# A change to a kernel

A Trainium2 kernel in raw Bass. Each change is traced through the code before it is run; then its result is given, and at the end why.

## The inputs

From the reference program:

~~~python
kernel_name = 'mk_conv_seq_d1_conv_nchw512_b19259'
_drawn_inputs = setup_inputs
def setup_inputs(seed: int = 0):
    np.random.seed(seed)
    _w = jnp.asarray
    def _rec_inputs():
        import jax
        import jax.numpy as jnp
        _gk = jax.random.key(seed)
        x = 7.22e-05 + 1 * jax.random.normal(jax.random.fold_in(_gk, 1), (16, 512, 32, 32), jnp.float32)
        return x
    x = _rec_inputs()
    def _L0_conv_setup():
        import jax, jax.numpy as jnp
        import numpy as np
        C = 512
        NUM_HEADS = 8
        HEAD_DIM = C // NUM_HEADS
        GROUPS = 32
        EPS = 1e-05
        def _group_norm(x, w, b):
            N, Cc, H, W = x.shape
            xg = x.reshape(N, GROUPS, Cc // GROUPS, H, W)
            mean = xg.mean(axis=(2, 3, 4), keepdims=True)
            var = xg.var(axis=(2, 3, 4), keepdims=True)
            xg = (xg - mean) * jax.lax.rsqrt(var + EPS)
            return xg.reshape(N, Cc, H, W) * w[None, :, None, None] + b[None, :, None, None]
        key = jax.random.key(seed)
        ks = jax.random.split(key, 7)
        N, H, W = (16, 32, 32)
        x = jax.random.normal(ks[0], (N, C, H, W), dtype=jnp.float32)
        norm_w = jax.random.normal(ks[1], (C,), dtype=jnp.float32) * 0.02 + 1.0
        norm_b = jax.random.normal(ks[2], (C,), dtype=jnp.float32) * 0.02
        qkv_w = jax.random.normal(ks[3], (3 * C, C), dtype=jnp.float32) * (1.0 / np.sqrt(C))
        qkv_b = jax.random.normal(ks[4], (3 * C,), dtype=jnp.float32) * 0.02
        proj_w = jax.random.normal(ks[5], (C, C), dtype=jnp.float32) * (1.0 / np.sqrt(C))
        proj_b = jax.random.normal(ks[6], (C,), dtype=jnp.float32) * 0.02
        return {'x': x, 'norm_w': norm_w, 'norm_b': norm_b, 'qkv_w': qkv_w, 'qkv_b': qkv_b, 'proj_w': proj_w, 'proj_b': proj_b}
    _L0_conv_all = _L0_conv_setup()
    _L0_conv_in = {k: v for k, v in _L0_conv_all.items() if k in ('norm_w', 'norm_b', 'qkv_w', 'qkv_b', 'proj_w', 'proj_b', )}
    del _L0_conv_all
    return {
        "x": x,
        "L0_conv_norm_w": _L0_conv_in["norm_w"],
        "L0_conv_norm_b": _L0_conv_in["norm_b"],
        "L0_conv_qkv_w": _L0_conv_in["qkv_w"],
        "L0_conv_qkv_b": _L0_conv_in["qkv_b"],
        "L0_conv_proj_w": _L0_conv_in["proj_w"],
        "L0_conv_proj_b": _L0_conv_in["proj_b"],
    }
def setup_inputs(seed=0):
    import zlib
    import numpy as np
    out = dict(_drawn_inputs(seed))
    spreads = {}
    factors = {'L0_conv_norm_w': 8.0,
     'L0_conv_qkv_b': 2.894,
     'L0_conv_proj_b': 21.776,
     'L0_conv_norm_b': 2.891}
    for name, (base, spread) in spreads.items():
        noise = np.random.default_rng([zlib.crc32(name.encode()), seed]).standard_normal(out[name].shape)
        drawn = base * np.exp(spread * noise) if base else spread * noise
        out[name] = jnp.asarray(drawn.astype(out[name].dtype))
    for name, factor in factors.items():
        out[name] = (out[name] * factor).astype(out[name].dtype)
    return out
~~~

## The kernel

This version passes the check below. Parts that the changes do not touch are left out, as marked.

~~~python
from contextlib import ExitStack
import concourse.bass as bass
from concourse import mybir
N_IMG, C, S = 16, 512, 1024
HEADS, D = 8, 64
P128 = 128
KT = C // P128
PAIRS = HEADS // 2
ST = S // P128
TILES = 2 * ST
GRP = 8
GW = 256
HALF = 512
# ... lines 14 to 31 stand in the diff
def qkv_at(q, has_next):
    j = found(QKV_SLOTS, q)
    return None if j is None or (j >= 18 and not has_next) else (j // CHUNKS + 1, j % CHUNKS)
# ... lines 35 to 41 stand in the diff
        if (j := qkv_at(q, has_next)) is not None and j[1] % 2 == 0:
            out.append(("qkv", j[0], j[1] // 2))
        if (c := proj_at(q, has_prev)) is not None and c % 2 == 0:
# ... lines 45 to 51 left out
def build(nc, x, wqkvT, bqkv, wpT, bp, gnw, gnb, ident_in, avg_in, out):
# ... lines 53 to 58 left out
    with ExitStack() as ctx:
        def sb(name, shape, dt=fp32):
            return ctx.enter_context(nc.sbuf_tensor(name, shape, dt))
        def sem(name):
            return ctx.enter_context(nc.semaphore(name))
# ... lines 64 to 66 left out
        Q = sb("Q", [P128, 2, 2, S], f32r)
        K = sb("K", [P128, 2, 2, 2, S], f32r)
        V = sb("V", [P128, 2, ST, 2, 2 * D], f32r)
# ... lines 70 to 72 left out
        a_hi = sb("a_hi", [P128, KT, S], f32r)
        a_lo = sb("a_lo", [P128, KT, S], f32r)
        x_t = sb("x_t", [P128, 2, S])
# ... lines 76 to 81 stand in the diff
        avg = sb("avg", [P128, P128])
        b_qkv = sb("b_qkv", [P128, 3 * PAIRS])
        b_p = sb("b_p", [P128, KT])
# ... lines 85 to 88 left out
        rcp = sb("rcp", [P128, TILES])
        rT = sb("rT", [TILES, P128])
        bn6 = sb("bn6", [P128, KT, 2, 6])
        gsum = sb("gsum", [P128, KT])
        gdev4 = sb("gdev4", [P128, KT, 4])
        gmean = sb("gmean", [P128, KT])
        gdev = sb("gdev", [P128, KT])
        gvar = sb("gvar", [P128, KT])
        grs = sb("grs", [P128, KT])
        m_half = sb("m_half", [P128, KT])
        gn_a = sb("gn_a", [P128, KT])
        gn_c = sb("gn_c", [P128, KT])
        ps_s = ctx.enter_context(nc.psum_tensor("ps_s", [P128, 2, S], fp32))
        ps_t = ctx.enter_context(nc.psum_tensor("ps_t", [P128, S], fp32))
        ps_o = ctx.enter_context(nc.psum_tensor("ps_o", [P128, HALF], fp32))
        ps_f = ctx.enter_context(nc.psum_tensor("ps_f", [P128, HALF], fp32))
# ... lines 105 to 108 left out
        vtrans_done = sem("vtrans_done")
        proj_done = sem("proj_done")
        rtrans_done = sem("rtrans_done")
# ... lines 112 to 118 stand in the diff
        h_hi_done = sem("h_hi_done")
# ... lines 120 to 126 stand in the diff
        rcopy_done = sem("rcopy_done")
        stat_done = sem("stat_done")
        gn_read = sem("gn_read")
        gn_done = sem("gn_done")
        h32_done = sem("h32_done")
        res_done = sem("res_done")
        w_lo_done = sem("w_lo_done")
# ... lines 134 to 139 stand in the diff
        half_set = sem("half_set")
        const_in = sem("const_in")
        w_raw_in = [sem(f"w_raw_in{i}") for i in range(4)]
# ... lines 143 to 148 stand in the diff
        res_in = [sem(f"res_in{i}") for i in range(RES)]
        res_out = [sem(f"res_out{i}") for i in range(RES)]
        block = ctx.enter_context(nc.Block())
        def over_images(eng, body):
            body(0, False, True)
            with eng.Fori(1, LAST) as n:
                body(n, True, True)
            body(LAST, True, False)
# ... lines 157 to 163 stand in the diff
            else:
                eng.wait_ge(proj_done, (n - 1) * PROJ + 2 * (kind[1] + 1))
        @block.sync
        def _(sp):
            sp.dma_start(ident[:], ident_in).then_inc(const_in, 16)
            sp.dma_start(avg[:], avg_in).then_inc(const_in, 16)
            sp.dma_start(b_qkv[:], bqkv).then_inc(const_in, 16)
            sp.dma_start(b_p[:], bp).then_inc(const_in, 16)
            sp.dma_start(gn_w[:], gnw).then_inc(const_in, 16)
            sp.dma_start(gn_b[:], gnb).then_inc(const_in, 16)
            def load_x(m, use):
                k, s = use % KT, use % 2
                if use in (0, 1):
                    if not (isinstance(m, int) and m == 0):
                        sp.wait_ge(h_lo_done, KT * m - 1 + use)
                elif use < 6:
                    sp.wait_ge(stat_done, KT * m + use - 1)
                else:
                    sp.wait_ge(h_lo_done, KT * m + use - 5)
                sp.dma_start(x_t[:, s, :], x[m, k * P128:(k + 1) * P128, :]).then_inc(x_in[s], 16)
            def load_w_raw(b):
# ... lines 185 to 190 left out
                if b >= 4:
                    sp.wait_ge(w_lo_done, b - 3)
                dst = prob[:, (b % 4) // 2, (b % 2) * HALF:(b % 2 + 1) * HALF]
                sp.dma_start(dst.rearrange("p (k o) -> p k o", k=KT),
                             src.rearrange("(k p) o -> p k o", p=P128)).then_inc(w_raw_in[b % 4], 16)
            def store_w(b):
                sp.wait_ge(w_hi_done, b + 1)
                sp.wait_ge(w_lo_done, b + 1)
                sp.dma_start(w_scr[b], w_stage(b).bitcast(fp32)).then_inc(w_stored[b % WSTAGE], 16)
# ... lines 200 to 209 stand in the diff
                sp.wait_ge(r_out, (P + 1) * 16)
                if not (isinstance(P, int) and P == 0):
                    sp.wait_ge(mul_done, P)
                sp.dma_start(R[0:D, :], r_scr[par, 0:1, :].broadcast_to((D, S))).then_inc(r_in, 16)
                sp.dma_start(R[D:P128, :], r_scr[par, 1:2, :].broadcast_to((D, S))).then_inc(r_in, 16)
            def res_use(m, c):
                return c % RES, m * (PROJ // RES) + c // RES + 1
            def load_res(m, c):
                s, uses = res_use(m, c)
                if not (isinstance(m, int) and m == 0 and c < RES):
                    sp.wait_ge(res_out[s], (uses - 1) * 16)
                mt, half = c // 2, c % 2
                sp.dma_start(res[:, s, :], x[m, mt * P128:(mt + 1) * P128, half * HALF:(half + 1) * HALF]
                             ).then_inc(res_in[s], 16)
            def store_res(m, c):
                s, _ = res_use(m, c)
                mt, half = c // 2, c % 2
                sp.wait_ge(res_done, m * PROJ + c + 1)
# ... lines 228 to 241 left out
            for s in range(WSTAGE):
                sp.wait_ge(w_stored[s], 16 * (3 * PAIRS + KT) // WSTAGE)
            for b in range(3):
# ... lines 245 to 252 stand in the diff
            def body(n, has_prev, has_next):
                blocks = block_list(has_prev, has_next)
                following = ([("qkv", 1, 0), ("qkv", 1, 1)] if has_next else [("proj", 0), ("proj", 1)])
                blocks_from = blocks + following
                def load_after(local):
# ... lines 258 to 263 left out
                    else:
                        slot = (16 * N_IMG - 4 + nxt - len(blocks)) % WRING
                    load_w(w_block(blocks_from[nxt]), slot)
# ... lines 267 to 283 stand in the diff
                            load_x(n + 1, k)
                        if (k := found(X_SLOTS, q)) is not None:
                            load_x(n + 1, KT + k)
            over_images(sp, body)
            spread_r(PAIRS * N_IMG - 1, 1)
            for c in range(RES):
                load_res(LAST, c)
            for m in range(WRING, KT):
                block_freed(sp, LAST + 1, ("proj", m - WRING))
                load_w(3 * PAIRS + m, (16 * N_IMG - 4 + m) % WRING)
            for c in range(PROJ):
                store_res(LAST, c)
                if c + RES < PROJ:
                    load_res(LAST, c + RES)
            for s in range(RES):
# ... lines 299 to 304 stand in the diff
                    pe.wait_ge(*fill_free[0])
                fill_free[0] = freed_by
            def three_passes(w, hi, lo, cols):
                steps = [(k, wh, mov) for k in range(KT) for wh, mov in ((0, hi), (0, lo), (1, hi))]
                for j, (k, wh, mov) in enumerate(steps):
                    last = nc.tensor.matmul(ps_f[:], w_ring[:, w, wh, k, :], mov[:, k, cols],
                                            start=(j == 0), stop=(j == len(steps) - 1))
                return last
            def qkv_chunk(P, c, ring, loads):
# ... lines 314 to 320 stand in the diff
                pe.wait_ge(h_lo_done, (m + 1) * KT)
            def proj_chunk(m, c, ring, loads):
                if c == 0:
                    pe.wait_ge(a_hi_done, (m + 1) * PAIRS)
                    pe.wait_ge(a_lo_done, (m + 1) * PAIRS)
                if c % 2 == 0:
                    pe.wait_ge(w_in[ring], loads * 16)
                half = c % 2
                take_fill_bank((res_done, m * PROJ + c + 1))
# ... lines 330 to 356 stand in the diff
                        last = nc.tensor.matmul(ps_s[:, i % 2, half * HALF:(half + 1) * HALF],
                                                Q[:, par, hd, t * P128:(t + 1) * P128],
                                                K[:, par, hd, hl, half * HALF:(half + 1) * HALF],
                                                start=(hl == 0), stop=(hl == 1))
                last.then_inc(scores_done, 1)
# ... lines 362 to 368 stand in the diff
                    for j, pt in enumerate((pt_hi, pt_lo)):
                        last = nc.tensor.matmul(ps_o[:, 0:GW], V[:, par, t, g // 4, :], pt[:, g % 2, t, :],
                                                start=(t == 0 and j == 0), stop=(t == ST - 1 and j == 1))
# ... lines 372 to 424 stand in the diff
        @block.scalar
        def _(act):
            def exp_tile(P, par, i):
                act.wait_ge(max_done, P * TILES + i + 1)
                if i == 0 and not (isinstance(P, int) and P < 2):
                    act.wait_ge(rcp_done, P - 1)
                nc.scalar.activation(prob[:, i % 2, :], ps_s[:, i % 2, :], ACT.Exp, bias=nmax[:, i % 2:i % 2 + 1],
                                     accum_out=rsum[:, par, i:i + 1]).then_inc(exp_done, 1)
            def pt_hi_tile(P, i):
                act.wait_ge(ptrans_done, P * TILES + i + 1)
                g = i // 2
                if i % 2 == 0 and (g >= 2 or not (isinstance(P, int) and P == 0)):
# ... lines 437 to 458 stand in the diff
                    nc.scalar.copy(o_tmp[0:D, :], ps_o[D:P128, 0:GW]).then_inc(o_copy_done, 1)
                else:
                    nc.scalar.copy(o_tmp[D:P128, :], ps_o[0:D, 0:GW]).then_inc(o_copy_done, 1)
            def a_hi_pair(P, p):
                act.wait_ge(mul_done, P + 1)
                if p == 0 and not (isinstance(P, int) and P == 0):
                    act.wait_ge(proj_done, P * 2)
                nc.scalar.copy(a_hi[:, p, :], U[:, p, :]).then_inc(a_hi_done, 1)
            def h_hi_tile(m, k):
                act.wait_ge(h32_done, m * KT + k + 1)
                if k == 0 and not (isinstance(m, int) and m == 0):
                    act.wait_ge(qkv_done, m * PAIRS * CHUNKS)
                nc.scalar.copy(h_hi[:, k, :], x_t[:, k % 2, :]).then_inc(h_hi_done, 1)
            act.wait_ge(const_in, 96)
            for b in range(3 * PAIRS + KT):
# ... lines 474 to 478 left out
                nc.scalar.mul(w_stage(b)[:, 0:HALF], src,
                              SCALE if is_q else 1.0).then_inc(w_hi_done, 1)
            for k in range(KT):
# ... lines 482 to 489 stand in the diff
                    p, i = q // TILES, q % TILES
                    P = n * PAIRS + p
                    if i + 1 < TILES:
                        exp_tile(P, p % 2, i + 1)
# ... lines 494 to 514 stand in the diff
        def _(dve):
            def as32(ap):
                return ap.bitcast(fp32)
            def max_tile(P, i):
                dve.wait_ge(scores_done, P * TILES + i + 1)
                nc.vector.tensor_reduce(nmax[:, i % 2:i % 2 + 1], ps_s[:, i % 2, :], AX, ALU.max,
                                        negate=True).then_inc(max_done, 1)
            def pt_lo_tile(P, i):
                dve.wait_ge(pt_hi_done, P * TILES + i + 1)
                g = i // 2
# ... lines 525 to 548 stand in the diff
                if g == 0 and not (isinstance(P, int) and P < PAIRS):
                    dve.wait_ge(a_lo_done, P - PAIRS + 1)
                own = slice(0, D) if g // 4 == 0 else slice(D, P128)
                nc.vector.tensor_tensor(U[own, p, (g % 4) * GW:(g % 4 + 1) * GW], ps_o[own, 0:GW], o_tmp[own, :],
                                        ALU.add).then_inc(o_add_done, 1)
            def recip(P, par):
                dve.wait_ge(exp_done, (P + 1) * TILES)
                if not (isinstance(P, int) and P == 0):
                    dve.wait_ge(rtrans_done, P)
                nc.vector.reciprocal(rcp[:], rsum[:, par, :]).then_inc(rcp_done, 1)
            def r_copy(P):
# ... lines 560 to 566 stand in the diff
                ins.then_inc(dve_step, 1)
                dve.wait_ge(dve_step, m * per + steps[0])
            GN_LINKS = 3 + 7
            def stats_tile(m, k):
                dve.wait_ge(x_in[k % 2], 16 * (m * KT + k // 2 + 1))
                for half in range(2):
                    ins = nc.vector.bn_stats(bn6[:, k, half, :], x_t[:, k % 2, half * HALF:(half + 1) * HALF])
                ins.then_inc(stat_done, 1)
            parts = bn6[:].rearrange("p k h (e f) -> p (k h e) f", f=3)
            means = parts[:, :, 1].rearrange("p (k e) -> p k e", e=4)
            def channel_means(m):
                dve.wait_ge(stat_done, (m + 1) * KT)
                nc.vector.tensor_reduce(gsum[:], means, AX, ALU.add).then_inc(gn_done, 1)
# ... lines 580 to 586 stand in the diff
                flat = gdev4[:].rearrange("p k e -> p (k e)")
                link(nc.vector.tensor_tensor(flat, flat, flat, ALU.mult), m, GN_LINKS)
                link(nc.vector.scalar_tensor_tensor(out=flat, in0=parts[:, :, 2], scalar=4.0 / S, in1=flat,
                                                    op0=ALU.mult, op1=ALU.add), m, GN_LINKS)
# ... lines 591 to 597 stand in the diff
                link(nc.vector.tensor_tensor(gvar[:], gvar[:], grs[:], ALU.mult), m, GN_LINKS)
                link(nc.vector.tensor_scalar(gvar[:], gvar[:], -0.5, 1.5, ALU.mult, ALU.add), m, GN_LINKS)
# ... lines 600 to 603 left out
            def h32_tile(m, k):
                dve.wait_ge(x_in[k % 2], 16 * (m * KT + 2 + k // 2 + 1))
                nc.vector.tensor_scalar(x_t[:, k % 2, :], x_t[:, k % 2, :], gn_a[:, k:k + 1], gn_c[:, k:k + 1],
                                        ALU.mult, ALU.add).then_inc(h32_done, 1)
            def proj_out(m, c):
                dve.wait_ge(proj_done, m * PROJ + c + 1)
                dve.wait_ge(res_in[c % RES], 16 * (m * (PROJ // RES) + c // RES + 1))
                nc.vector.scalar_tensor_tensor(out=res[:, c % RES, :], in0=ps_f[:], scalar=b_p[:, c // 2:c // 2 + 1],
                                               in1=res[:, c % RES, :], op0=ALU.add, op1=ALU.add).then_inc(res_done, 1)
            dve.wait_ge(const_in, 96)
            for p in range(PAIRS):
                last = nc.vector.tensor_scalar(b_qkv[:, 3 * p:3 * p + 1], b_qkv[:, 3 * p:3 * p + 1], SCALE, None, ALU.mult)
            last.then_inc(bias_done, 1)
            def w_lo(b):
                dve.wait_ge(w_hi_done, b + 1)
                src = prob[:, (b % 4) // 2, (b % 2) * HALF:(b % 2 + 1) * HALF]
                hi, lo = w_stage(b)[:, 0:HALF], w_stage(b)[:, HALF:]
                is_q = b < 3 * PAIRS and b % 3 == 0
                nc.vector.scalar_tensor_tensor(out=lo, in0=src, scalar=SCALE if is_q else 1.0, in1=as32(hi),
                                               op0=ALU.mult, op1=ALU.subtract).then_inc(w_lo_done, 1)
            for b in range(3 * PAIRS + KT):
# ... lines 625 to 627 left out
                if b == 10:
                    channel_means(0)
                    deviations(0)
                    group_variance(0)
# ... lines 632 to 684 stand in the diff
        def _(pool):
            def h_lo_tile(m, k):
# ... lines 687 to 723 stand in the diff
def kernel(x, L0_conv_norm_w, L0_conv_norm_b, L0_conv_qkv_w, L0_conv_qkv_b, L0_conv_proj_w, L0_conv_proj_b):
    import numpy as np
# ... lines 726 to 747 left out
~~~

## The check

Each version is built for the chip and then run in the instruction-level simulator with its race detector on. The run must end, and the outputs must be finite and agree with the reference within bounds. A version can fail by a data race, a semaphore race, a deadlock, NaN or inf, wrong values, a read of memory that it has not written, or a refusal by the build. The simulator fills memory that was never written with NaN and refuses most reads of bytes that still belong to an earlier tile. The race detector takes semaphore waits and drains, with what follows from them, as order. Queue order serves between TensorE's matmuls and transposes, except in the row-tile case below; on another engine it does not order a compute instruction's write after an earlier compute instruction's read, whatever the distance. It also counts as data races, when nothing orders them, two engines on one PSUM bank and 32-partition quadrant, reads included; two matmuls from different row tiles of one tiling mode into one bank and quadrant; and two Pool instructions in which different Q7 cores both read or both write the same 16 partitions, the cores being counted from each operand's start partition. A wait on an engine's compute instruction covers its earlier compute instructions. Most reads of SBUF or PSUM bytes last written under another tensor's name are refused, padding included.

## Change 1, to the kernel above

~~~diff
--- before.py
+++ after.py
@@ -14,18 +14,20 @@
 EPS = 1e-5
 SCALE = D ** -0.5
 CHUNKS = 6
+COLUMN = (1, 2, 0)
+PIECES = 4
 PROJ = 2 * KT
-RES = 4
+RES = 2
 WRING = 2
 WSTAGE = 8
 LAST = N_IMG - 1
-QKV_SLOTS = [16 * p + i for p in range(3) for i in (1, 3, 5, 7, 9, 11)] + [48 + i for i in (5, 6, 8, 9, 11, 13)]
-VT_SLOTS = [14, 30, 46, 63]
+QKV_SLOTS = [16 * p + i for p in range(3) for i in (1, 3, 5, 7, 9, 11)] + [48 + i for i in (5, 6, 7, 8, 10, 12)]
+VT_SLOTS = [16 * p + i for p in range(4) for i in (8, 10, 12, 14)]
 PROJ_SLOTS = [13, 15, 29, 31, 45, 47, 49, 51]
-STAT_SLOTS = [16, 18, 20, 22]
-GN_MEAN_SLOT, GN_VAR_SLOT = 24, 26
+STAT_SLOTS = [7, 9, 11, 13]
+GN_MEAN_SLOT, GN_VAR_SLOT = 18, 20
 NORM_SLOTS = [44, 46, 49, 51]
-A_HI_SLOTS = [6, 53, 55, 57]
+A_HI_SLOTS = [8, 53, 55, 57]
 X_SLOTS = [33, 34, 47, 50]
 def found(slots, q):
     return slots.index(q) if q in slots else None
@@ -35,7 +37,8 @@
 def proj_at(q, has_prev):
     return found(PROJ_SLOTS, q) if has_prev else None
 def vt_at(q, has_next):
-    return q in VT_SLOTS and (q != VT_SLOTS[-1] or has_next)
+    j = found(VT_SLOTS, q)
+    return None if j is None or (j >= 12 and not has_next) else (j // PIECES + 1, j % PIECES)
 def block_list(has_prev, has_next):
     out = []
     for q in range(PAIRS * TILES):
@@ -76,6 +79,7 @@
         U = sb("U", [P128, PAIRS, S])
         R = sb("R", [P128, S])
         v32 = sb("v32", [P128, S])
+        kq32 = sb("kq32", [P128, 2, HALF])
         o_tmp = sb("o_tmp", [P128, GW])
         res = sb("res", [P128, RES, HALF])
         ident = sb("ident", [P128, P128])
@@ -112,7 +116,7 @@
         gavg_done = sem("gavg_done")
         exp_done = sem("exp_done")
         pt_hi_done = sem("pt_hi_done")
-        qkv_hi_done = sem("qkv_hi_done")
+        qkv32_done = sem("qkv32_done")
         v_hi_done = sem("v_hi_done")
         o_copy_done = sem("o_copy_done")
         a_hi_done = sem("a_hi_done")
@@ -120,7 +124,6 @@
         w_hi_done = sem("w_hi_done")
         max_done = sem("max_done")
         pt_lo_done = sem("pt_lo_done")
-        qk_lo_done = sem("qk_lo_done")
         v_lo_done = sem("v_lo_done")
         o_add_done = sem("o_add_done")
         rcp_done = sem("rcp_done")
@@ -134,6 +137,8 @@
         bias_done = sem("bias_done")
         dve_step = sem("dve_step")
         root_done = sem("root_done")
+        kq_hi_done = sem("kq_hi_done")
+        split_done = sem("split_done")
         mul_done = sem("mul_done")
         a_lo_done = sem("a_lo_done")
         h_lo_done = sem("h_lo_done")
@@ -143,6 +148,7 @@
         w_stored = [sem(f"w_stored{i}") for i in range(WSTAGE)]
         w_in = [sem(f"w_in{i}") for i in range(WRING)]
         k_copied = sem("k_copied")
+        q_moved = [sem(f"q_moved{i}") for i in range(2)]
         x_in = [sem(f"x_in{i}") for i in range(2)]
         r_out = sem("r_out")
         r_in = sem("r_in")
@@ -157,7 +163,7 @@
         def w_stage(b):
             return (a_hi, a_lo)[b // 4 % 2][:, b % 4, :]
         def w_block(kind):
-            return 3 * (kind[1] % PAIRS) + kind[2] if kind[0] == "qkv" else 3 * PAIRS + kind[1]
+            return 3 * (kind[1] % PAIRS) + COLUMN[kind[2]] if kind[0] == "qkv" else 3 * PAIRS + kind[1]
         def block_freed(eng, n, kind):
             if kind[0] == "qkv":
                 eng.wait_ge(qkv_done, (n * PAIRS + kind[1]) * CHUNKS + 2 * (kind[2] + 1))
@@ -200,10 +206,15 @@
             def load_w(b, slot):
                 sp.dma_start(w_ring[:, slot].rearrange("p a k o -> p (a k o)").bitcast(fp32), w_scr[b]).then_inc(w_in[slot], 16)
             def copy_k(P, par, half):
-                sp.wait_ge(qk_lo_done, P * 4 + 3 + half)
+                sp.wait_ge(split_done, P * 4 + 1 + half)
                 cols = slice(half * HALF, (half + 1) * HALF)
                 sp.dma_start(K[D:P128, par, 0, :, cols].bitcast(fp32), K[0:D, par, 0, :, cols].bitcast(fp32)).then_inc(k_copied, 16)
                 sp.dma_start(K[0:D, par, 1, :, cols].bitcast(fp32), K[D:P128, par, 1, :, cols].bitcast(fp32)).then_inc(k_copied, 16)
+            def move_q(P, par, half):
+                sp.wait_ge(split_done, P * 4 + 3 + half)
+                cols = slice(half * HALF, (half + 1) * HALF)
+                sp.dma_start(Q[D:P128, par, 0, cols].bitcast(fp32), kq32[0:D, half, :]).then_inc(q_moved[half], 16)
+                sp.dma_start(Q[0:D, par, 1, cols].bitcast(fp32), kq32[D:P128, half, :]).then_inc(q_moved[half], 16)
             def spread_r(P, par):
                 sp.wait_ge(rcopy_done, P + 1)
                 sp.dma_start(r_scr[par].rearrange("h (t s) -> (h t) s", s=P128), rT[:]).then_inc(r_out, 16)
@@ -245,8 +256,10 @@
                 if b >= WRING:
                     block_freed(sp, 0, ("qkv", 0, b - WRING))
                 load_w(b, b % WRING)
-            copy_k(0, 0, 0)
-            copy_k(0, 0, 1)
+            for half in range(2):
+                copy_k(0, 0, half)
+            for half in range(2):
+                move_q(0, 0, half)
             for t in range(WRING):
                 block_freed(sp, 0, ("qkv", 0, 3 - WRING + t))
                 load_w(w_block(("qkv", 1, t)), (3 + t) % WRING)
@@ -267,17 +280,20 @@
                 for q in range(PAIRS * TILES):
                     p, i = q // TILES, q % TILES
                     P = n * PAIRS + p
-                    if i == 1 and (p > 0 or has_prev):
+                    if i == 2 and (p > 0 or has_prev):
                         spread_r(P - 1, (p - 1) % 2)
                     if (j := qkv_at(q - 1, has_next)) is not None and j[1] % 2 == 1:
                         load_after(blocks.index(("qkv", j[0], j[1] // 2)))
                     if (c := proj_at(q - 1, has_prev)) is not None and c % 2 == 1:
                         load_after(blocks.index(("proj", c // 2)))
-                    if (j := qkv_at(q - 2, has_next)) is not None and j[1] in (2, 3):
-                        copy_k(n * PAIRS + j[0], j[0] % 2, j[1] - 2)
+                    if (j := qkv_at(q - 2, has_next)) is not None:
+                        if j[1] < 2:
+                            copy_k(n * PAIRS + j[0], j[0] % 2, j[1])
+                        elif j[1] >= 4:
+                            move_q(n * PAIRS + j[0], j[0] % 2, j[1] - 4)
                     if (c := proj_at(q - 2, has_prev)) is not None:
                         store_res(n - 1, c)
-                    if (c := proj_at(q + 3, has_prev)) is not None:
+                    if (c := proj_at(q + 1, has_prev)) is not None:
                         load_res(n - 1, c)
                     if has_next:
                         if (k := found(STAT_SLOTS, q + 1)) is not None:
@@ -299,6 +315,7 @@
                 sp.wait_ge(res_out[s], 16 * N_IMG * PROJ // RES)
         @block.tensor
         def _(pe):
+            o_free = [None]
             fill_free = [None]
             def take_fill_bank(freed_by):
                 if fill_free[0] is not None:
@@ -314,7 +331,7 @@
                 if c % 2 == 0:
                     pe.wait_ge(w_in[ring], loads * 16)
                 half = c % 2
-                take_fill_bank((qk_lo_done, P * 4 + c + 1) if c < 4 else (qkv_hi_done, P * CHUNKS + c + 1))
+                take_fill_bank((qkv32_done, P * CHUNKS + c + 1))
                 three_passes(ring, h_hi, h_lo, slice(half * HALF, (half + 1) * HALF)).then_inc(qkv_done, 1)
             def h_ready(m):
                 pe.wait_ge(h_hi_done, (m + 1) * KT)
@@ -330,27 +347,27 @@
                 three_passes(ring, a_hi, a_lo, slice(half * HALF, (half + 1) * HALF)).then_inc(proj_done, 1)
             def group_average(m, step):
                 pe.wait_ge(gn_done, 2 * m + 1 + step)
-                take_fill_bank((gn_read, 2 * m + 1 + step))
-                nc.tensor.matmul(ps_f[:, 0:KT], avg[:], gsum[:], start=True, stop=True).then_inc(gavg_done, 1)
-            def transpose_v(P, tiles_before):
-                pe.wait_ge(qkv_hi_done, (P + 1) * CHUNKS)
-                if tiles_before is not None:
-                    pe.wait_ge(pt_lo_done, tiles_before)
-                for t in range(ST):
-                    last = nc.tensor.transpose(ps_t[:, t * P128:(t + 1) * P128], v32[:, t * P128:(t + 1) * P128], ident[:])
+                o_free[0] = (gn_read, 2 * m + 1 + step)
+                nc.tensor.matmul(ps_o[:, GW:GW + KT], avg[:], gsum[:], start=True, stop=True).then_inc(gavg_done, 1)
+            def transpose_v(P, piece):
+                pe.wait_ge(qkv32_done, P * CHUNKS + 3 + piece // 2)
+                o_free[0] = (v_lo_done, P * PIECES + piece + 1)
+                for j in range(2):
+                    t = 2 * piece + j
+                    last = nc.tensor.transpose(ps_o[:, GW + j * P128:GW + (j + 1) * P128], v32[:, t * P128:(t + 1) * P128], ident[:])
                 last.then_inc(vtrans_done, 1)
-            def transpose_p(P, i, v_before):
-                if v_before is not None:
-                    pe.wait_ge(v_lo_done, v_before)
-                elif i > 0 or not (isinstance(P, int) and P == 0):
+            def transpose_p(P, i):
+                if i > 0 or not (isinstance(P, int) and P == 0):
                     pe.wait_ge(pt_lo_done, P * TILES + i)
                 for t in range(ST):
                     last = nc.tensor.transpose(ps_t[:, t * P128:(t + 1) * P128], prob[:, i % 2, t * P128:(t + 1) * P128], ident[:])
                 last.then_inc(ptrans_done, 1)
             def scores(P, par, i):
                 if i == 0:
-                    pe.wait_ge(qk_lo_done, (P + 1) * 4)
                     pe.wait_ge(k_copied, (P + 1) * 64)
+                    pe.wait_ge(q_moved[0], (P + 1) * 32)
+                if i == ST // 2:
+                    pe.wait_ge(q_moved[1], (P + 1) * 32)
                 hd, t = i // ST, i % ST
                 for half in range(2):
                     for hl in range(2):
@@ -362,7 +379,10 @@
             def pv_group(P, par, g):
                 pe.wait_ge(pt_lo_done, P * TILES + 2 * g + 2)
                 if g == 0:
-                    pe.wait_ge(v_lo_done, P + 1)
+                    pe.wait_ge(v_lo_done, (P + 1) * PIECES)
+                if o_free[0] is not None:
+                    pe.wait_ge(*o_free[0])
+                    o_free[0] = None
                 if g > 0 or not (isinstance(P, int) and P == 0):
                     pe.wait_ge(o_add_done, P * GRP + g)
                 for t in range(ST):
@@ -372,53 +392,54 @@
                 last.then_inc(pv_done, 1)
             def transpose_r(P):
                 pe.wait_ge(rcp_done, P + 1)
-                take_fill_bank((rcopy_done, P + 1))
-                nc.tensor.transpose(ps_f[0:TILES, 0:P128], rcp[:], ident[:]).then_inc(rtrans_done, 1)
+                o_free[0] = (rcopy_done, P + 1)
+                nc.tensor.transpose(ps_o[0:TILES, GW:GW + P128], rcp[:], ident[:]).then_inc(rtrans_done, 1)
             pe.wait_ge(const_in, 96)
             group_average(0, 0)
+            pe.wait_ge(gn_read, 1)
             group_average(0, 1)
+            pe.wait_ge(gn_read, 2)
             h_ready(0)
             for c in range(CHUNKS):
                 qkv_chunk(0, c, c // 2 % WRING, c // 2 // WRING + 1)
-            transpose_v(0, None)
+            for piece in range(PIECES):
+                if piece > 0:
+                    pe.wait_ge(v_lo_done, piece)
+                transpose_v(0, piece)
             scores(0, 0, 0)
             scores(0, 0, 1)
             def body(n, has_prev, has_next):
-                fill_free[0] = (qkv_hi_done, (n * PAIRS + 1) * CHUNKS)
+                fill_free[0] = (qkv32_done, (n * PAIRS + 1) * CHUNKS)
+                o_free[0] = (v_lo_done, (n * PAIRS + 1) * PIECES)
                 blocks = block_list(has_prev, has_next)
                 for q in range(PAIRS * TILES):
                     p, i = q // TILES, q % TILES
                     P = n * PAIRS + p
-                    v_before = None
-                    if q == 0:
-                        v_before = P + 1
-                    elif vt_at(q - 1, has_next):
-                        v_before = n * PAIRS + VT_SLOTS.index(q - 1) + 2
                     pe.wait_ge(exp_done, P * TILES + i + 1)
                     if i + 2 < TILES:
                         scores(P, p % 2, i + 2)
                     elif p < PAIRS - 1 or has_next:
                         scores(P + 1, (p + 1) % 2, i + 2 - TILES)
-                    transpose_p(P, i, v_before)
+                    transpose_p(P, i)
+                    if i == 0 and (p > 0 or has_prev):
+                        pv_group(P - 1, (p - 1) % 2, GRP - 1)
+                        transpose_r(P - 1)
+                    if i > 0 and i % 2 == 0:
+                        pv_group(P, p % 2, i // 2 - 1)
                     if has_next and q in (GN_MEAN_SLOT, GN_VAR_SLOT):
                         group_average(n + 1, (GN_MEAN_SLOT, GN_VAR_SLOT).index(q))
-                    if i == 0 and (p > 0 or has_prev):
-                        transpose_r(P - 1)
-                        pv_group(P - 1, (p - 1) % 2, GRP - 1)
-                    if i > 0 and i % 2 == 0:
-                        pv_group(P, p % 2, i // 2 - 1)
+                    if (j := vt_at(q, has_next)) is not None:
+                        transpose_v(n * PAIRS + j[0], j[1])
                     if (j := qkv_at(q, has_next)) is not None:
                         if j == (PAIRS, 0):
                             h_ready(n + 1)
                         qkv_chunk(n * PAIRS + j[0], j[1], *block_use(n, blocks.index(("qkv", j[0], j[1] // 2))))
                     if (c := proj_at(q, has_prev)) is not None:
                         proj_chunk(n - 1, c, *block_use(n, blocks.index(("proj", c // 2))))
-                    if vt_at(q, has_next):
-                        transpose_v(n * PAIRS + VT_SLOTS.index(q) + 1, P * TILES + i + 1)
             over_images(pe, body)
             last_pair = PAIRS * N_IMG - 1
+            pv_group(last_pair, (PAIRS - 1) % 2, GRP - 1)
             transpose_r(last_pair)
-            pv_group(last_pair, (PAIRS - 1) % 2, GRP - 1)
             for c in range(PROJ):
                 u = 16 * N_IMG - 4 + c // 2
                 proj_chunk(LAST, c, u % WRING, u // WRING + 1)
@@ -437,22 +458,21 @@
                     act.wait_ge(pv_done, P * GRP + g - 1)
                 nc.scalar.copy(pt_hi[:, g % 2, :, (i % 2) * P128:(i % 2 + 1) * P128],
                                ps_t[:].rearrange("p (t s) -> p t s", s=P128)).then_inc(pt_hi_done, 1)
-            def qkv_hi(P, par, p, c):
+            def qkv32(P, p, c):
                 t, half = c // 2, c % 2
                 cols = slice(half * HALF, (half + 1) * HALF)
+                b = 3 * p + COLUMN[t]
                 act.wait_ge(qkv_done, P * CHUNKS + c + 1)
-                b = 3 * p + t
+                if t == 0 and not (isinstance(P, int) and P == 0):
+                    act.wait_ge(q_moved[half], P * 32)
                 if t == 2:
-                    nc.scalar.activation(v32[:, cols], ps_f[:], ACT.Identity, bias=b_qkv[:, b:b + 1]).then_inc(qkv_hi_done, 1)
-                    return
-                A = Q[0:D, par, 0, cols] if t == 0 else K[0:D, par, 0, 0, cols]
-                B = Q[D:P128, par, 1, cols] if t == 0 else K[D:P128, par, 1, 0, cols]
-                nc.scalar.activation(A, ps_f[0:D, :], ACT.Identity, bias=b_qkv[0:D, b:b + 1])
-                nc.scalar.activation(B, ps_f[D:P128, :], ACT.Identity, bias=b_qkv[D:P128, b:b + 1]).then_inc(qkv_hi_done, 1)
-            def v_hi(P, par):
-                act.wait_ge(vtrans_done, P + 1)
-                dst = V[:, par].rearrange("p t h c -> p (t h) c")[:, :, 0:D]
-                nc.scalar.copy(dst, ps_t[:].rearrange("p (a c) -> p a c", c=D)).then_inc(v_hi_done, 1)
+                    act.wait_ge(split_done, P * 4 + 1 + half)
+                nc.scalar.activation(v32[:, cols] if t == 1 else kq32[:, half, :], ps_f[:], ACT.Identity,
+                                     bias=b_qkv[:, b:b + 1]).then_inc(qkv32_done, 1)
+            def v_hi(P, par, piece):
+                act.wait_ge(vtrans_done, P * PIECES + piece + 1)
+                dst = V[:, par, 2 * piece:2 * piece + 2].rearrange("p t h c -> p (t h) c")[:, :, 0:D]
+                nc.scalar.copy(dst, ps_o[:, GW:2 * GW].rearrange("p (a c) -> p a c", c=D)).then_inc(v_hi_done, 1)
             def o_copy(P, g):
                 act.wait_ge(pv_done, P * GRP + g + 1)
                 if g // 4 == 0:
@@ -482,8 +502,9 @@
                 h_hi_tile(0, k)
             act.wait_ge(bias_done, 1)
             for c in range(CHUNKS):
-                qkv_hi(0, 0, 0, c)
-            v_hi(0, 0)
+                qkv32(0, 0, c)
+            for piece in range(PIECES):
+                v_hi(0, 0, piece)
             exp_tile(0, 0, 0)
             def body(n, has_prev, has_next):
                 for q in range(PAIRS * TILES):
@@ -494,21 +515,26 @@
                     elif p < PAIRS - 1 or has_next:
                         exp_tile(P + 1, (p + 1) % 2, i + 1 - TILES)
                     pt_hi_tile(P, i)
-                    if vt_at(q, has_next):
-                        o = VT_SLOTS.index(q) + 1
-                        v_hi(n * PAIRS + o, o % 2)
+                    if (j := vt_at(q - 1, has_next)) is not None:
+                        act.wait_ge(vtrans_done, (n * PAIRS + j[0]) * PIECES + j[1] + 1)
+                    if has_next and q - 1 in (GN_MEAN_SLOT, GN_VAR_SLOT):
+                        act.wait_ge(gavg_done, 2 * (n + 1) + 1 + (GN_MEAN_SLOT, GN_VAR_SLOT).index(q - 1))
                     if i == 1 and (p > 0 or has_prev):
+                        act.wait_ge(rtrans_done, P)
                         o_copy(P - 1, GRP - 1)
                     if i >= 3 and i % 2 == 1:
                         o_copy(P, (i - 3) // 2)
+                    if (j := vt_at(q - 1, has_next)) is not None:
+                        v_hi(n * PAIRS + j[0], j[0] % 2, j[1])
                     if (j := qkv_at(q - 1, has_next)) is not None:
-                        qkv_hi(n * PAIRS + j[0], j[0] % 2, j[0] % PAIRS, j[1])
+                        qkv32(n * PAIRS + j[0], j[0] % PAIRS, j[1])
                     if (k := found(A_HI_SLOTS, q)) is not None and (k > 0 or has_prev):
                         a_hi_pair(n * PAIRS + k - 1, (k - 1) % PAIRS)
                     if has_next and (k := found(NORM_SLOTS, q - 1)) is not None:
                         h_hi_tile(n + 1, k)
             over_images(act, body)
             last_pair = PAIRS * N_IMG - 1
+            act.wait_ge(rtrans_done, last_pair + 1)
             o_copy(last_pair, GRP - 1)
             a_hi_pair(last_pair, PAIRS - 1)
         @block.vector
@@ -525,24 +551,10 @@
                 cols = slice((i % 2) * P128, (i % 2 + 1) * P128)
                 nc.vector.tensor_tensor(pt_lo[:, g % 2, :, cols], ps_t[:].rearrange("p (t s) -> p t s", s=P128),
                                         as32(pt_hi[:, g % 2, :, cols]), ALU.subtract).then_inc(pt_lo_done, 1)
-            def qk_lo(P, par, p, c):
-                t, half = c // 2, c % 2
-                cols = slice(half * HALF, (half + 1) * HALF)
-                b = 3 * p + t
-                dve.wait_ge(qkv_hi_done, P * CHUNKS + c + 1)
-                low, up = slice(0, D), slice(D, P128)
-                for hd, own, other in ((0, low, up), (1, up, low)):
-                    if t == 0:
-                        dst, hi = Q[other, par, hd, cols], Q[own, par, hd, cols]
-                    else:
-                        dst, hi = K[own, par, hd, 1, cols], K[own, par, hd, 0, cols]
-                    last = nc.vector.scalar_tensor_tensor(out=dst, in0=ps_f[own, :], scalar=b_qkv[own, b:b + 1],
-                                                          in1=as32(hi), op0=ALU.add, op1=ALU.subtract)
-                last.then_inc(qk_lo_done, 1)
-            def v_lo(P, par):
-                dve.wait_ge(v_hi_done, P + 1)
-                both = V[:, par].rearrange("p t h c -> p (t h) c")
-                nc.vector.tensor_tensor(both[:, :, D:2 * D], ps_t[:].rearrange("p (a c) -> p a c", c=D),
+            def v_lo(P, par, piece):
+                dve.wait_ge(v_hi_done, P * PIECES + piece + 1)
+                both = V[:, par, 2 * piece:2 * piece + 2].rearrange("p t h c -> p (t h) c")
+                nc.vector.tensor_tensor(both[:, :, D:2 * D], ps_o[:, GW:2 * GW].rearrange("p (a c) -> p a c", c=D),
                                         as32(both[:, :, 0:D]), ALU.subtract).then_inc(v_lo_done, 1)
             def o_add(P, p, g):
                 dve.wait_ge(o_copy_done, P * GRP + g + 1)
@@ -560,7 +572,7 @@
                 dve.wait_ge(rtrans_done, P + 1)
                 if not (isinstance(P, int) and P == 0):
                     dve.wait_ge(r_out, P * 16)
-                nc.vector.tensor_copy(rT[:], ps_f[0:TILES, 0:P128]).then_inc(rcopy_done, 1)
+                nc.vector.tensor_copy(rT[:], ps_o[0:TILES, GW:GW + P128]).then_inc(rcopy_done, 1)
             steps = [0]
             def link(ins, m, per=24):
                 steps[0] += 1
@@ -580,7 +592,7 @@
             def deviations(m):
                 dve.wait_ge(gavg_done, 2 * m + 1)
                 steps[0] = 0
-                nc.vector.tensor_scalar(gmean[:], ps_f[:, 0:KT], 0.25, None, ALU.mult).then_inc(gn_read, 1)
+                nc.vector.tensor_scalar(gmean[:], ps_o[:, GW:GW + KT], 0.25, None, ALU.mult).then_inc(gn_read, 1)
                 dve.wait_ge(gn_read, 2 * m + 1)
                 every = gmean[:].rearrange("p (k o) -> p k o", o=1).broadcast_to((P128, KT, 4))
                 link(nc.vector.tensor_tensor(gdev4[:], means, every, ALU.subtract), m, GN_LINKS)
@@ -591,7 +603,7 @@
                 nc.vector.tensor_reduce(gsum[:], gdev4[:], AX, ALU.add).then_inc(gn_done, 1)
             def group_variance(m):
                 dve.wait_ge(gavg_done, 2 * m + 2)
-                nc.vector.tensor_scalar(gvar[:], ps_f[:, 0:KT], 0.25, EPS, ALU.mult, ALU.add).then_inc(gn_read, 1)
+                nc.vector.tensor_scalar(gvar[:], ps_o[:, GW:GW + KT], 0.25, EPS, ALU.mult, ALU.add).then_inc(gn_read, 1)
             def coefficients(m):
                 dve.wait_ge(root_done, m + 1)
                 link(nc.vector.tensor_tensor(gvar[:], gvar[:], grs[:], ALU.mult), m, GN_LINKS)
@@ -632,53 +644,50 @@
                     coefficients(0)
             for k in range(KT):
                 h32_tile(0, k)
-            dve.wait_ge(bias_done, 1)
-            for c in range(4):
-                qk_lo(0, 0, 0, c)
-            v_lo(0, 0)
+            for piece in range(PIECES):
+                v_lo(0, 0, piece)
             max_tile(0, 0)
             max_tile(0, 1)
             def body(n, has_prev, has_next):
                 for q in range(PAIRS * TILES):
                     p, i = q // TILES, q % TILES
                     P = n * PAIRS + p
+                    if i == TILES - 1:
+                        recip(P, p % 2)
                     if i + 2 < TILES:
                         max_tile(P, i + 2)
                     elif p < PAIRS - 1 or has_next:
                         max_tile(P + 1, i + 2 - TILES)
                     pt_lo_tile(P, i)
-                    if vt_at(q, has_next):
-                        o = VT_SLOTS.index(q) + 1
-                        v_lo(n * PAIRS + o, o % 2)
+                    j = vt_at(q - 1, has_next)
+                    if j is not None:
+                        dve.wait_ge(v_hi_done, (n * PAIRS + j[0]) * PIECES + j[1] + 1)
                     if i == 1 and (p > 0 or has_prev):
                         o_add(P - 1, (p - 1) % PAIRS, GRP - 1)
+                        r_copy(P - 1)
                     if i >= 3 and i % 2 == 1:
                         o_add(P, p, (i - 3) // 2)
-                    if (j := qkv_at(q - 1, has_next)) is not None and j[1] < 4:
-                        qk_lo(n * PAIRS + j[0], j[0] % 2, j[0] % PAIRS, j[1])
+                    if j is not None:
+                        v_lo(n * PAIRS + j[0], j[0] % 2, j[1])
                     if (c := proj_at(q - 1, has_prev)) is not None:
                         proj_out(n - 1, c)
-                    if i == 0 and (p > 0 or has_prev):
-                        r_copy(P - 1)
-                    if i == TILES - 1:
-                        recip(P, p % 2)
                     if has_next:
                         if (k := found(STAT_SLOTS, q)) is not None:
                             stats_tile(n + 1, k)
                             if k == KT - 1:
                                 channel_means(n + 1)
-                        if q == GN_MEAN_SLOT:
+                        if q == GN_MEAN_SLOT + 1:
                             deviations(n + 1)
-                        if q == GN_VAR_SLOT:
+                        if q == GN_VAR_SLOT + 1:
                             group_variance(n + 1)
-                        if q == GN_VAR_SLOT + 1:
+                        if q == GN_VAR_SLOT + 2:
                             coefficients(n + 1)
                         if (k := found(NORM_SLOTS, q)) is not None:
                             h32_tile(n + 1, k)
             over_images(dve, body)
             last_pair = PAIRS * N_IMG - 1
+            o_add(last_pair, PAIRS - 1, GRP - 1)
             r_copy(last_pair)
-            o_add(last_pair, PAIRS - 1, GRP - 1)
             for c in range(PROJ):
                 proj_out(LAST, c)
         @block.gpsimd
@@ -687,37 +696,57 @@
                 pool.wait_ge(h_hi_done, m * KT + k + 1)
                 nc.gpsimd.tensor_tensor(h_lo[:, k, :], x_t[:, k % 2, :], h_hi[:, k, :].bitcast(fp32),
                                         ALU.subtract).then_inc(h_lo_done, 1)
+                pool.wait_ge(h_lo_done, m * KT + k + 1)
+            def split_kq(P, par, c):
+                t, half = c // 2, c % 2
+                cols = slice(half * HALF, (half + 1) * HALF)
+                pool.wait_ge(qkv32_done, P * CHUNKS + c + 1)
+                rows = (slice(0, D), slice(D, P128))
+                hi = [Q[rows[hd], par, hd, cols] if t == 2 else K[rows[hd], par, hd, 0, cols] for hd in range(2)]
+                for hd in range(2):
+                    ins = nc.gpsimd.tensor_copy(hi[hd], kq32[rows[hd], half, :])
+                ins.then_inc(kq_hi_done, 1)
+                pool.wait_ge(kq_hi_done, P * 4 + (c if c < 2 else c - 2) + 1)
+                for hd in range(2):
+                    lo = kq32[rows[hd], half, :] if t == 2 else K[rows[hd], par, hd, 1, cols]
+                    ins = nc.gpsimd.tensor_tensor(lo, kq32[rows[hd], half, :], hi[hd].bitcast(fp32), ALU.subtract)
+                ins.then_inc(split_done, 1)
+                pool.wait_ge(split_done, P * 4 + (c if c < 2 else c - 2) + 1)
             def divide_pair(P, p):
                 pool.wait_ge(r_in, (P + 1) * 32)
                 pool.wait_ge(o_add_done, (P + 1) * GRP)
                 nc.gpsimd.tensor_tensor(U[:, p, :], U[:, p, :], R[:], ALU.mult).then_inc(mul_done, 1)
+                pool.wait_ge(mul_done, P + 1)
             def a_lo_pair(P, p):
                 pool.wait_ge(a_hi_done, P + 1)
                 nc.gpsimd.tensor_tensor(a_lo[:, p, :], U[:, p, :], a_hi[:, p, :].bitcast(fp32),
                                         ALU.subtract).then_inc(a_lo_done, 1)
+                pool.wait_ge(a_lo_done, P + 1)
             def root(m):
                 pool.wait_ge(gn_read, 2 * m + 2)
                 nc.gpsimd.tensor_tensor(grs[:], gvar[:], m_half[:], ALU.pow).then_inc(root_done, 1)
+                pool.wait_ge(root_done, m + 1)
             nc.gpsimd.memset(m_half[:], -0.5).then_inc(half_set, 1)
             pool.wait_ge(half_set, 1)
             root(0)
             for k in range(KT):
                 h_lo_tile(0, k)
+            for c in (0, 1, 4, 5):
+                split_kq(0, 0, c)
             def body(n, has_prev, has_next):
-                P = n * PAIRS
-                if has_prev:
-                    divide_pair(P - 1, PAIRS - 1)
-                    a_lo_pair(P - 1, PAIRS - 1)
-                divide_pair(P, 0)
-                if has_next:
-                    root(n + 1)
-                divide_pair(P + 1, 1)
-                if has_next:
-                    for k in range(KT):
+                for q in range(PAIRS * TILES):
+                    p, i = q // TILES, q % TILES
+                    P = n * PAIRS + p
+                    if has_next and (k := found(NORM_SLOTS, q - 1)) is not None:
                         h_lo_tile(n + 1, k)
-                divide_pair(P + 2, 2)
-                for p in range(PAIRS - 1):
-                    a_lo_pair(P + p, p)
+                    if (j := qkv_at(q - 1, has_next)) is not None and j[1] not in (2, 3):
+                        split_kq(n * PAIRS + j[0], j[0] % 2, j[1])
+                    if i == 4 and (p > 0 or has_prev):
+                        divide_pair(P - 1, (p - 1) % PAIRS)
+                    if (k := found(A_HI_SLOTS, q)) is not None and (k > 0 or has_prev):
+                        a_lo_pair(n * PAIRS + k - 1, (k - 1) % PAIRS)
+                    if has_next and q == GN_VAR_SLOT + 1:
+                        root(n + 1)
             over_images(pool, body)
             divide_pair(PAIRS * N_IMG - 1, PAIRS - 1)
             a_lo_pair(PAIRS * N_IMG - 1, PAIRS - 1)
~~~

### Trace

1. Hunks in order.
   - Constants: `COLUMN = (1, 2, 0)`, `PIECES = 4`, `RES` 4 to 2, and most slot tables move.
   - `vt_at` returns (pair, piece).
   - `kq32` is new, 2×512 fp32 = 4096 B per partition. `res` shrinks by 4096 B.
   - Semaphores: `qkv32_done`, `kq_hi_done`, `split_done` and `q_moved[2]` arrive. `qkv_hi_done` and `qk_lo_done` leave.
   - `w_block` maps through `COLUMN`.
   - SP: `copy_k` waits on `split_done`, `move_q` is new, and the prologue and body issue points move.
   - PE: `o_free` guards `ps_o`. Averages, V transposes and the rcp transpose move to `ps_o[:, GW:]`.
   - ACT: `qkv32` and `v_hi` pieces, with extra waits before `o_copy`.
   - DVE: `qk_lo` goes, `v_lo` is in pieces, and `recip`/`r_copy` move.
   - Pool: `split_kq`, self waits, and a per-slot body.

2. Space: +4096 B for `kq32` and −4096 B for `res` leave the SBUF total unchanged. PSUM allocations are unchanged.

3. `ps_o` is 512 fp32 columns, one bank, so PE, ACT and DVE must never meet in it. Trace i=8 and 9.
   - PE i=8: `pv_group(P, 3)`, then `transpose_v` piece 0 into columns 256:512.
   - ACT i=9: waits `vtrans_done`, runs `o_copy(P,3)`, then `v_hi`.
   - DVE i=9: waits `v_hi_done`, then runs `o_add`, then `v_lo`.
   - PE i=10: `pv_group` waits `o_free` = `v_lo_done`, and `o_add_done`.
   
   The accesses form one chain. The next PV's start clears bank bits, but each transpose is complete and consumed by then.

4. Rcp transpose: PE i=0 runs `pv_group(P-1, 7)`, then `transpose_r`. ACT i=1 waits `rtrans_done` ≥ P before `o_copy`. DVE does `o_add`, which waits `o_copy_done`, then `r_copy`. PE i=2 waits `rcopy_done`. This is ordered. `recip` at i=15 needs `exp_done` (P+1)*16; `exp_tile(15)` is issued at ACT i=14, so nothing cycles.

5. Averages at q=18 and 20: ACT at 19 and 21 waits `gavg_done` first. DVE's `o_add` follows `o_copy`, then `deviations`/`group_variance` read `ps_o`, and PE waits `gn_read` at its next PV. `root` at Pool q=21 waits `gn_read` 2m+2, and `coefficients` at q=22 waits `root_done`. In the prologue, explicit `gn_read` waits 1 and 2 separate the uses.

6. V pieces: V is now chunks 2 and 3. Piece 0 waits `qkv32_done` P*6+3 and piece 2 waits P*6+4, matching the halves of `v32`. At the tight spot q=56, PE runs `transpose_p(56)` first, ACT then does `pt_hi` and `qkv32` for chunk 2 (slot 55), and `transpose_v` proceeds. `v32` is overwritten only after ACT has passed the `vtrans_done` wait for piece 3 of the pair before. `V[:, par]` is rewritten at i=9; its last reader, PV of P-1, was covered by `pv_done` at i=1.

7. `kq32`: K chunks wait `q_moved[half]` ≥ P*32 (two DMAs of 16 per pair per half). Q chunks wait `split_done` ≥ P*4+1+half, so Pool's K read is over. `split_kq` indices are 1, 2, 3, 4 for c = 0, 1, 4, 5. `move_q` waits 3+half, and `copy_k` waits 1+half. Scores i=0 needs `k_copied` (P+1)*64 and `q_moved[0]`, and i=8 needs `q_moved[1]`. For the last pair, slots 58 and 60 move at SP q=60 and 62, and scores for tile 0 come at q=62. No cycle is seen.

8. Pool cores: the instructions on partitions 64:128 count cores from partition 64, unlike the 128-partition ones. Each group ends with a self wait (`split_done`, `h_lo_done`, `mul_done`, `a_lo_done`), so differing core maps never overlap. Inside `split_kq`, the two copies touch disjoint partitions and `kq_hi_done` is waited on before the subtracts. All operands are in SBUF, as the Trainium skill's GPSIMD page requires, since that engine cannot touch PSUM.

9. `res` with two slots: loads at 44, 46, 48, 50 and stores at 47, 49, 51, 53. The load for c=6 at q=48 needs the store of c=4 at 47. The load for c=7 at 50 needs the store of c=5 at 49. The counts 16*(m*4+c//2+1) agree.

10. Does every weight load follow the new column order? In the body, `w_block(("qkv", p, 0))` gives 3p+1, the K block, and `qkv32` for t=0 takes bias 3p+`COLUMN[0]` = 3p+1. These agree. The first pair's loads sit in the prologue loop, whose lines are unchanged:
    `for b in range(3):` … `load_w(b, b % WRING)`.
    `load_w` copies `w_scr[b]` with no `COLUMN`. So b=0 goes to ring 0, b=1 to ring 1, and b=2 to ring 0 after `block_freed(sp, 0, ("qkv", 0, 0))`.

11. Who consumes them? PE runs `qkv_chunk(0, c, c // 2 % WRING, ...)`: chunks 0,1 use ring 0 (block 0), chunks 2,3 ring 1 (block 1), chunks 4,5 ring 0 (block 2). Which column is block 0? `is_q = b < 3 * PAIRS and b % 3 == 0` scales it by `SCALE`, so block 0 is Q. The removed code also took t=0 as Q and t=2 as V with b = 3*p + t. `store_w(b)` writes `w_scr[b]` in that same order. The source-selection lines of `load_w_raw` are left out, but the scaling and the body's mapping fix the meaning of each index.

12. Consequence for image 0, pair 0: `split_kq` for c=0,1 stores scaled Q-weight products with K's bias into K. `v32` receives K-weight products with V's bias. Q receives unscaled V-weight products with Q's scaled bias. No semaphore count notices, because shapes and loads match. The values are finite. Heads 0 and 1 of image 0 then average K rows instead of V rows, and `norm_w` is multiplied by 8, so those rows are of order 8. The projection of 128 of 512 channels carries an error of order 4 into every output of image 0, far above rounding.

13. Later pairs: the next prologue loads use `w_block(("qkv", 1, t))`, and pair 0 of the next image goes through `w_block` with `kind[1] % PAIRS` = 0. Only the very first pair is wrong.

14. `move_q` carries an fp32 remainder into f32r storage through a bitcast. The Trainium skill does not say how that is checked; the weight staging travels through the same kind of bitcast DMA, and the remainder is tiny. A builder refusal remains a small possibility.

15. Weighing: bank sharing in `ps_o`, the `kq32` reuse and the slot order trace clean. The prologue loads are certain to be in the old column order on every schedule. The forecast is a run that ends without a race and gives finite but wrong outputs for image 0.

Verdict before the run: it gives wrong values (chance of passing: 4 in 100).

### Result

The version deadlocked.

~~~text
DeadlockException: Deadlock detected!
simulate(): machine quiescent with 30 timeline(s) still parked — deadlock:
  core 0 I-10878: parked on SemWait { wait: SyncWait { sync_type: semaphore, id: 159, ant_name: Some("res_in0"), wait_mode: sem_ge_imm, wait_value: Some(992), wait_reg: None }, receive_overhead_ns: 7 }
  core 0 I-11500: parked on SemWait { wait: SyncWait { sync_type: semaphore, id: 97, ant_name: Some("barrier_Pool_Activation_PE_DVE_SP_release"), wait_mode: sem_ge_imm, wait_value: Some(1), wait_reg: None }, receive_overhead_ns: 4 }
  core 0 I-11508: parked on SemWait { wait: SyncWait { sync_type: semaphore, id: 96, ant_name: Some("barrier_Pool_Activation_PE_DVE_SP_gather"), wait_mode: sem_ge_imm, wait_value: Some(4), wait_reg: None }, receive_overhead_ns: 8 }
  core 0 I-7148: parked on SemWait { wait: SyncWait { sync_type: semaphore, id: 126, ant_name: Some("res_done"), wait_mode: sem_ge_imm, wait_value: Some(123), wait_reg: None }, receive_overhead_ns: 29 }
[cut]
~~~

## Trying a fix

The cut message shows `I-10878` waiting for `res_in0` at 992 and `I-7148` for `res_done` at 123. With `RES = 2`, 992 = 16*(15*4+1+1) is DVE's `proj_out(15, 2)`. PE needs 123 = 15*8+2+1 to take the fill bank for chunk 3. SP preloads only residual chunks 0 and 1, then `block_freed` for `m = 3` wants `proj_done` 15*8+4 = 124, chunk 3 itself, before `load_res(LAST, 2)`. That closes the cycle; `RES` 4 had hidden it by preloading chunks 2 and 3. The repair must interleave the last weight loads with the residual stores and loads, which keeps two slots. Separately, steps 10 to 13 rightly find pair 0's prologue loading blocks without `COLUMN`; `w_block` mends that.

~~~diff
--- before.py
+++ after.py
@@ -256,5 +256,5 @@
                 if b >= WRING:
                     block_freed(sp, 0, ("qkv", 0, b - WRING))
-                load_w(b, b % WRING)
+                load_w(w_block(("qkv", 0, b)), b % WRING)
             for half in range(2):
                 copy_k(0, 0, half)
@@ -305,11 +305,12 @@
             for c in range(RES):
                 load_res(LAST, c)
-            for m in range(WRING, KT):
-                block_freed(sp, LAST + 1, ("proj", m - WRING))
-                load_w(3 * PAIRS + m, (16 * N_IMG - 4 + m) % WRING)
             for c in range(PROJ):
                 store_res(LAST, c)
                 if c + RES < PROJ:
                     load_res(LAST, c + RES)
+                m = WRING + c // 2
+                if c % 2 == 1 and m < KT:
+                    block_freed(sp, LAST + 1, ("proj", m - WRING))
+                    load_w(3 * PAIRS + m, (16 * N_IMG - 4 + m) % WRING)
             for s in range(RES):
                 sp.wait_ge(res_out[s], 16 * N_IMG * PROJ // RES)
~~~

After stores 1 and 3, `proj_done` has already reached 122 and 124, so weight blocks 2 and 3 load before chunks 4 and 6 need them, and residual chunk 2 no longer waits on chunk 3. Counts, ring slots and space stay the same. The prologue now brings K, V, Q in the order its consumers expect. The remaining risk is a race or a precision fault that the deadlock hid, above all around `ps_o` or the `kq32` bitcast; the printed waits appear to order both. Chance of passing: 77 in 100.

The patched version passed the check.

The run confirms that both hunks together pass; neither ran alone, so the weight order as a fault rests on the code, and the patched version was not run on a chip. The patch cures the cycle and keeps the change whole. The try said that the last weight loads must be interleaved, but only the load of block 3, with its wait for 124, had to come after `load_res(LAST, 2)`; the load of block 2 could have stayed where it was. The patch so adds some order that the cycle did not call for: the load of weight block 2 was free at `proj_done` 122, but now also stands behind `load_res(LAST, 3)`, which waits for chunk 1's store. The load of block 3 likewise follows chunk 3's store.

## Why change 1 failed

The deciding rule comes from the code: one engine meets its waits in program order, so no wait on SP may need work fed by a load that SP issues later. Before the change, four preloaded residual chunks protected the tail.

A second rule concerns the weights: producer and consumer must use one order. With `COLUMN` absent, the unchanged `load_w(b, b % WRING)` agreed with the old Q, K, V order.

A chip would hang too on the first fault: the Trainium skill's DMA page puts the semaphore wait on the issuing sequencer, ahead of dispatch, so SP cannot pass it.

The trace in hindsight. Step 9 stopped early. It checked the `res` slots only inside the body ("loads at 44, 46, 48, 50 and stores at 47, 49, 51, 53"), and those figures hold. It never visited SP's lines after `over_images(sp, body)`, and step 15 assumed that the run would end. Setting the tail's wait for 124 against `take_fill_bank((res_done, m * PROJ + c + 1))` closes the cycle on paper.

Steps 10 to 13 named a second fault, which the printed lines support and the patched version mends. Its numerical effect was not seen, because the deadlock prevented any comparison. Step 15 ranked it first for want of the tail trace.

Step 7 misread one wait: it put the need for `q_moved[1]` at i=8, but the code has `if i == ST // 2`, which is 4. The tile at i=4 is the first that reads the second half of `Q`, so the code is right.

To carry over. When a change shrinks a buffer ring, trace the epilogue as well as the loop. For each wait between the prefetch and the refill, count how many ring entries the awaited work consumes.
